# A change to a kernel

A Trainium2 kernel in Tile for eight cores. Each change is traced through the code before it is run; then its result is given, and at the end why.

## The inputs

From the reference program:

~~~python
kernel_name = 'mk_macaron_d1_jaxref_r8_b209a5'
~~~

The reference program's inputs, by name, type and shape, before any split over the cores:

~~~text
L0_attn_hidden_states: bfloat16 [4, 256, 256]
L0_attn_Wq: bfloat16 [256, 256]
L0_attn_Wk: bfloat16 [256, 256]
L0_attn_Wv: bfloat16 [256, 256]
L0_attn_Wo: bfloat16 [256, 256]
L0_attn_learnable_bias: bfloat16 [32, 128]
L0_attn_softmax_offset: bfloat16 [32]
L0_ffn_gate_w: bfloat16 [64, 256]
L0_ffn_w_gate: bfloat16 [64, 256, 176]
L0_ffn_w_up: bfloat16 [64, 256, 176]
L0_ffn_w_down: bfloat16 [64, 176, 256]
L0_ffn_sw_gate: bfloat16 [256, 352]
L0_ffn_sw_up: bfloat16 [256, 352]
L0_ffn_sw_down: bfloat16 [352, 256]
~~~

## The kernel

This version passes the check below.

~~~python
import numpy as np
import ml_dtypes
import concourse.bass as bass
from concourse import mybir
BF = mybir.dt.bfloat16
F32 = mybir.dt.float32
FR = mybir.dt.float32r
AF = mybir.ActivationFunctionType
OP = mybir.AluOpType
AX = mybir.AxisListType
ET = mybir.EngineType
BIG = 2048.0
NEG = -30000.0
ALL = ("core_a", "core_b", "hbm")
def input_shard_spec():
    return {
        "L0_ffn_w_gate": (ALL, None, None),
        "L0_ffn_w_up": (ALL, None, None),
        "L0_ffn_w_down": (ALL, None, None),
    }
def _core_tokens(r):
    b, h = r // 2, r % 2
    return b * 256 + np.concatenate([np.arange(64) + 64 * h, np.arange(64) + 192 - 64 * h])
def _constants():
    bf = ml_dtypes.bfloat16
    t = np.arange(128)
    tri = (t[:, None] < t[None, :]).astype(np.float32) - BIG * np.eye(128, dtype=np.float32)
    ceo = np.broadcast_to((t[None, :] >= 64), (128, 128)).astype(np.float32)
    coe = np.broadcast_to((t[:, None] < 64), (128, 128)).astype(np.float32)
    iota = np.broadcast_to(np.repeat(np.arange(32), 8)[None, :], (128, 256)).astype(np.float32)
    comb = (t[:, None] % 2 == np.arange(2)[None, :]) * np.array([-1.0, 1.0], np.float32)
    cb = np.concatenate([np.eye(128), tri, np.ones((128, 128)), ceo, coe, iota, comb], 1).astype(bf)
    sel = np.zeros((64, 16, 128), np.float32)
    for s in range(16):
        for p in range(128):
            sel[4 * s + p // 32, s, p] = 1
    sel = sel.reshape(64, 2048).astype(bf)
    mask4 = (((t // 8) % 4)[:, None] == np.arange(4)[None, :]) * (8.0 ** -0.5)
    maske = np.zeros((128, 2, 8), np.float32)
    for k in range(2):
        for p in range(128):
            maske[p, k, 4 * k + p // 32] = 1
    cf = np.concatenate([np.eye(128), (t % 32)[:, None], mask4, maske.reshape(128, 16)], 1).astype(np.float32)
    tok = np.stack([_core_tokens(r) for r in range(8)])
    a2 = np.zeros((8, 128, 8, 256), np.float32)
    rope = np.zeros((8, 128, 512), np.float32)
    inv = 1.0 / 10000.0 ** (np.arange(4, dtype=np.float32) / 4)
    for r in range(8):
        cols = np.concatenate([tok[r], tok[r ^ 1]])
        for q in range(8):
            a2[r, :, q, :] = (tok[q][:, None] < cols[None, :]) - BIG * (tok[q][:, None] == cols[None, :])
        own, oth = tok[r], tok[r ^ 1]
        keys = np.concatenate([blk[64 * k:64 * k + 64][::-1] for k in range(2) for blk in (own, oth)])
        f = (keys % 256)[None, :].astype(np.float32) * inv[t % 4][:, None].astype(np.float32)
        rope[r, :, :256] = np.cos(f)
        rope[r, :, 256:] = np.sin(f)
    tt = np.zeros((8, 512, 4), np.float32)
    tt[:, :256] = NEG
    return cb, sel, cf, a2.reshape(8, 128, 2048).astype(bf), rope, tt.astype(bf)
def kernel(tc, ins, outs):
    nc = tc.nc
    groups = [list(range(8))]
    x_d, out = ins["L0_attn_hidden_states"], outs[0]
    cb_n, sel_n, cf_n, a2_n, rope_n, tt_n = _constants()
    cb_d, sel_d, cf_d = nc.inline_tensor(cb_n, "c_cb"), nc.inline_tensor(sel_n, "c_sel"), nc.inline_tensor(cf_n, "c_cf")
    a2_d, rope_d, tt_d = nc.inline_tensor(a2_n, "c_a2"), nc.inline_tensor(rope_n, "c_rope"), nc.inline_tensor(tt_n, "c_tt")
    tbl = nc.dram_tensor("bias_tbl", [8, 512, 4], BF)
    with tc.sbuf_pool(name="w", bufs=1) as wp, tc.sbuf_pool(name="s", bufs=1) as sp, \
            tc.psum_pool(name="pa", bufs=8) as pa, \
            tc.manual_schedule(engines={ET.PE, ET.DVE, ET.Activation, ET.Pool}):
        def ps():
            return pa.tile([128, 512], F32, name="ps")
        x_all = wp.tile([128, 8, 256], BF, name="x_all")
        xv = x_d.rearrange("b (q p) h -> p b q h", q=4)
        xt = x_all[:].rearrange("p (b two) h -> p b two h", two=2)
        gw = wp.tile([64, 256], BF, name="gw")
        cb = wp.tile([128, 898], BF, name="cb")
        cf = wp.tile([128, 149], F32, name="cf")
        nc.scalar.dma_start(out=gw[:], in_=ins["L0_ffn_gate_w"][:, :])
        nc.sync.dma_start(out=xt[0:64, :, 0, :], in_=xv[:, :, 0, :])
        nc.scalar.dma_start(out=xt[64:128, :, 0, :], in_=xv[:, :, 3, :])
        nc.sync.dma_start(out=xt[0:64, :, 1, :], in_=xv[:, :, 1, :])
        nc.sync.dma_start(out=xt[64:128, :, 1, :], in_=xv[:, :, 2, :])
        wz = wp.tile([128, 512], BF, name="wz")
        nc.vector.memset(wz[:], 0.0)
        def warm(n):
            t = ps()
            for i in range(n):
                nc.tensor.matmul(t[:, 0:512], wz[:, 0:128], wz[:], start=True, stop=True)
        warm(8)
        pid_s = nc.sync.snap(nc.sync.partition_id())
        pid_v = nc.vector.snap(nc.vector.partition_id())
        half_s = nc.sync.snap(pid_s % 2)
        oth_v = nc.vector.snap((pid_v // 2) * 2 + ((pid_v % 2) * -1 + 1))
        ident, tri, ones, ceo, coe = (cb[:, 128 * i:128 * i + 128] for i in range(5))
        iota, comb = cb[:, 640:896], cb[:4, 896:898]
        identf, cvec, mask4, maske = cf[:, 0:128], cf[:, 128:129], cf[:, 129:133], cf[:, 133:149]
        nc.sync.dma_start(out=cf[:], in_=cf_d[:, :])
        lb = wp.tile([32, 128], BF, name="lb")
        nc.sync.dma_start(out=lb[:], in_=ins["L0_attn_learnable_bias"][:, :])
        nc.sync.dma_start(out=tbl[:, :, :], in_=tt_d[:, :, :])
        wgu = wp.tile([128, 2, 8, 2, 176], BF, name="wgu")
        for j, nm in enumerate(("L0_ffn_w_gate", "L0_ffn_w_up")):
            nc.sync.dma_start(out=wgu[:, j].rearrange("p e c i -> p e (c i)"), in_=ins[nm].rearrange("e (p c) i -> p e (c i)", c=2))
        swr = sp.tile([128, 2, 2, 352], FR, name="swr", tag="kz")
        swb = wp.tile([128, 2, 2, 352], BF, name="swb")
        nc.sync.dma_start(out=swb[:, 0], in_=ins["L0_ffn_sw_gate"].rearrange("(p c) i -> p c i", c=2))
        nc.sync.dma_start(out=swb[:, 1], in_=ins["L0_ffn_sw_up"].rearrange("(p c) i -> p c i", c=2))
        a2 = wp.tile([128, 8, 256], BF, name="a2")
        nc.sync.dma_start(out=a2[:], in_=a2_d[bass.ds(pid_s, 1), :, :].rearrange("a p (r c) -> p (a r) c", r=8))
        wd = wp.tile([88, 2, 8, 256], BF, name="wd")
        for ic in range(2):
            nc.sync.dma_start(out=wd[:, ic], in_=ins["L0_ffn_w_down"].rearrange("e (c p) h -> c p e h", c=2)[ic])
        sel = wp.tile([64, 2048], BF, name="sel")
        nc.sync.dma_start(out=sel[:], in_=sel_d[:, :])
        lbT = wp.tile([128, 32], BF, name="lbT")
        def bias_table():
            plb = pa.tile([128, 32], BF, name="ps")
            nc.tensor.transpose(plb[:], lb[:], ident[:32, :32])
            nc.scalar.copy(out=lbT[:], in_=plb[:])
            nc.sync.dma_start(out=tbl[:, 256:384, :].rearrange("g d m -> d g m"), in_=lbT[:].rearrange("d (g m) -> d g m", m=4))
        mhalf = wp.tile([128, 8], F32, name="mhalf")
        nc.gpsimd.memset(mhalf[:], -0.5)
        bigt = wp.tile([128, 1], F32, name="bigt")
        nc.gpsimd.memset(bigt[:], BIG)
        nc.gpsimd.dma_start(out=cb[:], in_=cb_d[:, :])
        vp = [wp.tile([128, 32, 64], FR, name="vp%d" % k) for k in range(2)]
        def clear_vp(k):
            nc.gpsimd.memset(vp[k][:].bitcast(F32), 0.0)
            nc.gpsimd.memset(vp[k][:, :, 56:64].bitcast(F32), 1.0)
        clear_vp(0)
        def rstd_into(dst, var, n):
            (nc.vector if n == 1 else nc.gpsimd).tensor_scalar(out=dst, in0=var, scalar1=1e-5, scalar2=None, op0=OP.add)
            nc.gpsimd.tensor_tensor(out=dst, in0=dst, in1=mhalf[:, 0:n], op=OP.pow)
        gsum = sp.tile([64, 1], F32, name="gsum")
        nc.vector.reduce_sum(gsum[:], gw[:], axis=AX.X)
        gmean = sp.tile([64, 1], F32, name="gmean")
        nc.vector.tensor_scalar(out=gmean[:], in0=gsum[:], scalar1=1.0 / 256, scalar2=None, op0=OP.mult)
        gc = sp.tile([64, 256], F32, name="gc")
        nc.vector.tensor_scalar(out=gc[:], in0=gw[:], scalar1=gmean[:], scalar2=None, op0=OP.subtract)
        gch = sp.tile([64, 256], BF, name="gch")
        nc.vector.tensor_copy(out=gch[:], in_=gc[:])
        gcl = sp.tile([64, 256], BF, name="gcl")
        nc.vector.tensor_tensor(out=gcl[:], in0=gc[:], in1=gch[:], op=OP.subtract)
        maskA = sp.tile([128, 8, 64], BF, name="maskA")
        top8 = sp.tile([128, 8, 8], F32, name="top8")
        mvx = sp.tile([128, 8, 2], F32, name="mvx")
        sx = sp.tile([128, 4, 2], F32, name="sx")
        nmx = sp.tile([128, 4], F32, name="nmx")
        sv = sp.tile([128, 8, 2], F32, name="sv")
        xT = sp.tile([128, 2, 4, 2, 128], BF, name="xT")
        sve = sv[:].rearrange("p (b two) v -> p two b v", two=2)
        mve = mvx[:].rearrange("p (b two) v -> p two b v", two=2)
        scr = sp.tile([128, 256], F32, name="scr")
        xo = sp.tile([128, 2, 256], BF, name="xo")
        so = sp.tile([128, 2, 3], F32, name="so")
        sxo = sp.tile([128, 2, 2], F32, name="sxo")
        xn = sp.tile([128, 2, 256], F32, name="xn")
        xnT = sp.tile([128, 2, 256], FR, name="xnT")
        def xstat(*rs):
            for r in rs:
                st = sp.tile([128, 6], F32, name="stx", bufs=2)
                nc.vector.bn_stats(out=st[:], in_=x_all[:, r, :])
                nc.vector.bn_aggr(out=mvx[:, r, :], in_=st[:])
        order = [[0, 2, 4, 6], [1, 3, 5, 7]]
        def turn_x(q):
            for half in range(2):
                pt = pa.tile([128, 2, 2, 128], BF, name="ps")
                for j in range(2):
                    for hc in range(2):
                        nc.tensor.transpose(pt[:, j, hc, :], x_all[:, order[q][2 * half + j], hc::2], ident)
                (nc.vector.tensor_copy if half else nc.scalar.copy)(out=xT[:, q, 2 * half:2 * half + 2], in_=pt[:])
        turn_x(0)
        pg = pa.tile([128, 2, 3, 64], BF, name="ps")
        for hc in range(2):
            for j, src in enumerate((gch, gcl, gw)):
                nc.tensor.transpose(pg[:, hc, j, :], src[:, hc::2], ident[:64, :64])
        gwT = wp.tile([128, 2, 3, 64], BF, name="gwT")
        nc.vector.tensor_copy(out=gwT[:], in_=pg[:])
        gwTf = wp.tile([128, 2, 64], F32, name="gwTf")
        nc.vector.tensor_copy(out=xo[:, 0:1, :], in_=x_all[:, bass.ds(pid_v, 1), :])
        nc.vector.tensor_copy(out=xo[:, 1:2, :], in_=x_all[:, bass.ds(oth_v, 1), :])
        turn_x(1)
        for i in range(2):
            nc.scalar.activation(out=scr[:], in_=xo[:, i, :], func=AF.Copy, accum_out=sxo[:, i, 0:1])
        bias_table()
        swdb = wp.tile([88, 4, 256], BF, name="swdb")
        nc.sync.dma_start(out=swdb[:], in_=ins["L0_ffn_sw_down"].rearrange("(c p) i -> p c i", c=4))
        rope = wp.tile([128, 512], F32, name="rope")
        nc.sync.dma_start(out=rope[:], in_=rope_d[bass.ds(pid_s, 1), :, :].rearrange("a p c -> p (a c)"))
        offb = wp.tile([128, 32], BF, name="offb")
        nc.sync.dma_start(out=offb[:], in_=ins["L0_attn_softmax_offset"][None, :].broadcast_to([128, 32]))
        offc = wp.tile([64, 8], BF, name="offc")
        off_d = ins["L0_attn_softmax_offset"]
        for m in range(4):
            nc.sync.dma_start(out=offc[32 + 8 * m:40 + 8 * m, :], in_=off_d.rearrange("(u m) -> m u", m=4)[m:m + 1, :].broadcast_to([8, 8]))
        wqkvo = wp.tile([128, 4, 2, 256], BF, name="wqkvo")
        for i, nm in enumerate(("Wq", "Wk", "Wv", "Wo")):
            nc.sync.dma_start(out=wqkvo[:, i], in_=ins["L0_attn_" + nm].rearrange("(c p) i -> p c i", c=2))
        nc.gpsimd.tensor_scalar(out=so[:, :, 0], in0=sxo[:, :, 0], scalar1=-1.0 / 256, scalar2=None, op0=OP.mult)
        for b in range(4):
            nc.scalar.activation(out=scr[:], in_=x_all[:, 2 * b + 1, :], func=AF.Copy, accum_out=sx[:, b, 0:1])
        nc.gpsimd.tensor_scalar(out=nmx[:], in0=sx[:, :, 0], scalar1=-1.0 / 256, scalar2=None, op0=OP.mult)
        for i in range(2):
            nc.scalar.activation(out=scr[:], in_=xo[:, i, :], func=AF.Square, bias=so[:, i, 0:1], accum_out=sxo[:, i, 1:2])
        nc.gpsimd.tensor_scalar(out=sxo[:, :, 1], in0=sxo[:, :, 1], scalar1=1.0 / 256, scalar2=1e-5, op0=OP.mult, op1=OP.add)
        nc.gpsimd.tensor_tensor(out=so[:, :, 1], in0=sxo[:, :, 1], in1=mhalf[:, 0:2], op=OP.pow)
        for b in range(4):
            nc.scalar.activation(out=scr[:], in_=x_all[:, 2 * b + 1, :], func=AF.Square, bias=nmx[:, b:b + 1], accum_out=sx[:, b, 1:2])
        nc.gpsimd.tensor_scalar(out=mve[:, 1], in0=sx[:], scalar1=1.0 / 256, scalar2=None, op0=OP.mult)
        xstat(0, 2)
        plogs = [ps(), ps()]
        plog3 = [p[:, 0:256].rearrange("p (r e) -> p r e", r=4) for p in plogs]
        for q in range(2):
            for j, r in enumerate(order[q]):
                n = 0
                for hc in range(2):
                    for v in range(2):
                        nc.tensor.matmul(plog3[q][:, j, :], xT[:, q, j, hc, :], gwT[:, hc, v, :], start=(n == 0), stop=(n == 3))
                        n += 1
        for i in range(2):
            nc.gpsimd.tensor_scalar(out=xn[:, i, :], in0=xo[:, i, :], scalar1=so[:, i, 0:1], scalar2=so[:, i, 1:2], op0=OP.add, op1=OP.mult)
        for q in range(2):
            for j, r in enumerate(order[q]):
                nc.vector.max(out=top8[:, r, :], in_=plog3[q][:, j, :])
            v2 = lambda t: t.rearrange("p (b two) e -> p b two e", two=2)[:, :, q, :]
            nc.vector.tensor_tensor(out=v2(maskA[:]), in0=plog3[q], in1=v2(top8[:])[:, :, 5:6].broadcast_to([128, 4, 64]), op=OP.is_ge)
        def own_turn():
            pxn = ps()
            pxn3 = pxn[:].rearrange("p (c s) -> p c s", c=2)
            for i in range(2):
                for hc in range(2):
                    nc.tensor.transpose(pxn3[:, hc, 128 * i:128 * i + 128], xn[:, i, hc::2], identf)
            nc.scalar.copy(out=xnT[:], in_=pxn3)
        def layernorm(dst, src, tag):
            st = sp.tile([128, 6], F32, name="st" + tag)
            mv = sp.tile([128, 2], F32, name="mv" + tag)
            nc.vector.bn_stats(out=st[:], in_=src)
            nc.vector.bn_aggr(out=mv[:], in_=st[:])
            rs = sp.tile([128, 1], F32, name="rs" + tag)
            rstd_into(rs[:], mv[:, 1:2], 1)
            nc.vector.tensor_scalar(out=dst, in0=src, scalar1=mv[:, 0:1], scalar2=rs[:], op0=OP.subtract, op1=OP.mult)
        def dispatch(mask, tag, fill=None):
            mown = sp.tile([128, 8, 8], BF, name="mown" + tag)
            nc.vector.tensor_copy(out=mown[:], in_=mask[:, :, bass.ds(pid_v * 8, 8)])
            pc = ps()
            pcv = pc[:, 0:64].rearrange("p (r e) -> p r e", r=8)
            pc4 = pc[:, 0:64].rearrange("p (b two e) -> p b two e", two=2, e=8)
            m4 = mown[:].rearrange("p (b two) e -> p b two e", two=2)
            mm = [(pcv, tri, mown[:]),
                  (pc4[:, :, 0, :], ceo, m4[:, :, 1, :]),
                  (pc4[:, :, 1, :], coe, m4[:, :, 0, :])]
            for s in range(1, 4):
                for h in range(2):
                    mm.append((pc4[:, s:4, :, :], ones, m4[:, 0:4 - s, h:h + 1, :].broadcast_to([128, 4 - s, 2, 8])))
            for i, (o, l, r) in enumerate(mm):
                nc.tensor.matmul(o, l, r, start=(i == 0), stop=(i == len(mm) - 1), skip_group_check=True)
            if fill is not None:
                fill()
            pos = sp.tile([128, 8, 8], BF, name="pos" + tag)
            nc.vector.tensor_scalar(out=pos[:], in0=pcv, scalar1=BIG, scalar2=None, op0=OP.add)
            Ds = []
            io = iota.rearrange("p (c e) -> p c e", e=8).unsqueeze(1)
            for q in range(4):
                D = sp.tile([128, 2, 32, 8], BF, name="D%s%d" % (tag, q), tag="D%d" % q)
                nc.vector.tensor_tensor(out=D[:], in0=pos[:, 2 * q:2 * q + 2, :].unsqueeze(2).broadcast_to([128, 2, 32, 8]),
                                        in1=io.broadcast_to([128, 2, 32, 8]), op=OP.is_equal)
                Ds.append(D)
            return Ds
        def onehot_pos(mask, nt, tag):
            pc = ps()
            n = 128 * nt
            for r in range(8):
                nc.tensor.matmul(pc[:64, 0:n], mask[:, r, :], a2[:, r, 0:n], start=(r == 0), stop=(r == 7))
            posT = sp.tile([64, 256], BF, name="posT" + tag, tag="posT")
            nc.scalar.activation(out=posT[:, 0:n], in_=pc[:64, 0:n], func=AF.Identity, bias=bigt[:64])
            OT = sp.tile([128, 16, n], FR if nt == 2 else BF, name="OT" + tag, tag="OT" + tag)
            return posT, OT
        def onehot_part(posT, OT, nt, j_, on_act):
            n = 128 * nt
            per = 512 // n
            k, q = j_ // (8 // per), (j_ % (8 // per)) * per
            po = ps()
            for j in range(per):
                s = 2 * (q + j) + k
                nc.tensor.matmul(po[:, j * n:j * n + n], sel[:, 128 * s:128 * s + 128], posT[:, 0:n], start=True, stop=True)
            src = po[:]
            if on_act:
                rp = sp.tile([128, 512], BF, name="rp", bufs=2)
                nc.scalar.copy(out=rp[:], in_=po[:])
                src = rp[:]
            (nc.gpsimd if on_act == 2 else nc.vector).tensor_scalar(out=OT[:, 8 * k + q:8 * k + q + per, :], in0=src.rearrange("p (a b) -> p a b", a=per), scalar1=cvec, scalar2=None, op0=OP.is_equal)
        cs = wp.tile([128, 2, 352], F32, name="cs")
        def colsums():
            for k in range(2):
                pcs = ps()
                for hc in range(2):
                    for e4 in range(4):
                        nc.tensor.matmul(pcs[32 * e4:32 * e4 + 32, 0:352], ones[:, 0:32], wgu[:, :, 4 * k + e4, hc, :],
                                         start=(hc == 0), stop=(hc == 1), tile_position=(0, 32 * e4))
                nc.scalar.copy(out=cs[:, k, :], in_=pcs[:, 0:352])
        def experts(Ds, xsrc, stat, tag, fills):
            first = stat is not None
            gx = [ps(), ps()]
            for r in range(8):
                for hc in range(2):
                    nc.tensor.matmul(gx[hc][:, 0:256], xsrc(r, hc), Ds[r // 2][:, r % 2].rearrange("p c e -> p (c e)"), start=(r == 0), stop=(r == 7))
            bT = [sp.tile([128, 256], BF, name="bT%s%d" % (tag, hc)) for hc in range(2)]
            for hc in range(2):
                f = nc.scalar.copy if hc else nc.vector.tensor_copy
                f(out=bT[hc][:].rearrange("p (e c) -> p e c", e=8), in_=gx[hc][:, 0:256].rearrange("p (c e) -> p e c", e=8))
            sl = None
            pl = ps()
            if first:
                psr = ps()
                for r in range(8):
                    nc.tensor.matmul(psr[:4, 0:256], stat[:, r, :], Ds[r // 2][:, r % 2].rearrange("p c e -> p (c e)"), start=(r == 0), stop=(r == 7))
                slr = sp.tile([4, 256], BF, name="slr")
                nc.scalar.copy(out=slr[:].rearrange("p (e c) -> p e c", e=8), in_=psr[:4, 0:256].rearrange("p (c e) -> p e c", e=8))
                ps4 = pl[:, 128:132].rearrange("p (k v) -> p k v", k=2)
                for k in range(2):
                    nc.tensor.matmul(ps4[:, k, :], slr[:, 128 * k:128 * k + 128], comb, start=True, stop=True)
                sl = sp.tile([128, 2, 2], F32, name="sl")
                nc.vector.tensor_copy(out=sl[:], in_=ps4)
                hr = sp.tile([128, 2], F32, name="hr")
                rr = sp.tile([128, 2], F32, name="rr")
                r2 = sp.tile([128, 2], F32, name="r2")
                nc.vector.tensor_scalar(out=hr[:], in0=sl[:, :, 1], scalar1=4.0, scalar2=4e-5, op0=OP.mult, op1=OP.add)
                nc.gpsimd.tensor_tensor(out=hr[:], in0=hr[:], in1=mhalf[:, 0:2], op=OP.pow)
                nc.gpsimd.tensor_scalar(out=rr[:], in0=hr[:], scalar1=2.0, scalar2=None, op0=OP.mult)
                nc.gpsimd.tensor_tensor(out=r2[:], in0=rr[:], in1=rr[:], op=OP.mult)
                clear_vp(1)
            fills[0]()
            pgu = [ps()[:, 0:352] for k in range(2)]
            for k in range(2):
                for hc in range(2):
                    for e4 in range(4):
                        e = 4 * k + e4
                        nc.tensor.matmul(pgu[k][32 * e4:32 * e4 + 32, :], bT[hc][:, 32 * e:32 * e + 32], wgu[:, :, e, hc, :],
                                         start=(hc == 0), stop=(hc == 1), tile_position=(0, 32 * e4))
            pl3 = pl[:, 0:128].rearrange("p (k e) -> p k e", k=2)
            vs = (0, 1) if first else (2,)
            for k in range(2):
                n = 0
                for hc in range(2):
                    for v in vs:
                        nc.tensor.matmul(pl3[:, k, :], bT[hc][:, 128 * k:128 * k + 128], gwT[:, hc, v, :], start=(n == 0), stop=(n == 2 * len(vs) - 1), skip_group_check=True)
                        n += 1
            hdt = F32 if first else BF
            hTs = []
            th = [sp.tile([128, 176], F32, name="th%s%d" % (tag, k), tag="th%d" % k) for k in range(2)]
            hid = [sp.tile([128, 176], hdt, name="hid%s%d" % (tag, k)) for k in range(2)]
            gu = []
            for k in range(2):
                if first:
                    tgu = sp.tile([128, 352], F32, name="tgu%d" % k)
                    gu.append((tgu[:, 0:176], tgu[:, 176:352]))
                else:
                    gu.append((pgu[k][:, 0:176], pgu[k][:, 176:352]))
            def fix(k, j):
                if first:
                    nc.vector.scalar_tensor_tensor(out=gu[k][j], in0=cs[:, k, 176 * j:176 * j + 176], scalar=sl[:, k, 0:1], in1=pgu[k][:, 176 * j:176 * j + 176], op0=OP.mult, op1=OP.add)
            def hidden(k):
                nc.vector.scalar_tensor_tensor(out=th[k][:], in0=th[k][:], scalar=1.0, in1=gu[k][0], op0=OP.add, op1=OP.mult)
                nc.vector.tensor_tensor(out=hid[k][:], in0=th[k][:], in1=gu[k][1], op=OP.mult)
            def turn(k):
                ph = pa.tile([128, 2, 128], hdt, name="ps")
                for ic in range(2):
                    nc.tensor.transpose(ph[:88, ic, :], hid[k][:, 88 * ic:88 * ic + 88], identf if first else ident)
                hT = [sp.tile([88, 2, 128], BF, name="hTh%s%d" % (tag, k))]
                nc.scalar.copy(out=hT[0][:], in_=ph[:88])
                if first:
                    hT.append(sp.tile([88, 2, 128], BF, name="hTl%d" % k))
                    nc.vector.tensor_tensor(out=hT[1][:], in0=ph[:88], in1=hT[0][:], op=OP.subtract)
                hTs.append(hT)
            mx = sp.tile([128, 2], F32, name="mx" + tag)
            ex = sp.tile([128, 2, 64], F32, name="ex" + tag)
            sm = sp.tile([128, 2], F32, name="sm" + tag)
            pk = sp.tile([128, 2, 8], F32, name="pk" + tag)
            wsl = sp.tile([128, 2], F32, name="wsl" + tag)
            fix(0, 0)
            for k in range(2):
                nc.scalar.activation(out=th[k][:], in_=gu[k][0], func=AF.Tanh, scale=hr[:, k:k + 1] if first else 0.5)
                if k == 0:
                    fix(0, 1)
                    fix(1, 0)
            fills[1]()
            hidden(0)
            nc.vector.tensor_reduce(out=mx[:], in_=pl3, axis=AX.X, op=OP.max, negate=True)
            if first:
                nc.vector.tensor_tensor(out=mx[:], in0=mx[:], in1=rr[:], op=OP.mult)
            fix(1, 1)
            hidden(1)
            turn(0)
            turn(1)
            fills[2]()
            for k in range(2):
                nc.scalar.activation(out=ex[:, k, :], in_=pl3[:, k, :], func=AF.Exp, bias=mx[:, k:k + 1], scale=rr[:, k:k + 1] if first else 1.0, accum_out=sm[:, k:k + 1])
            nc.vector.tensor_tensor(out=pk[:], in0=ex[:, :, bass.ds(pid_v * 8, 8)], in1=maske.rearrange("p (k e) -> p k e", k=2), op=OP.mult)
            nc.vector.reduce_sum(wsl[:], pk[:], axis=AX.X)
            nc.vector.reciprocal(out=sm[:], in_=sm[:])
            nc.vector.tensor_tensor(out=wsl[:], in0=wsl[:], in1=sm[:], op=OP.mult)
            if first:
                nc.vector.tensor_tensor(out=wsl[:], in0=wsl[:], in1=r2[:], op=OP.mult)
            ys = []
            for k in range(2):
                py = ps()
                n = 0
                for b in hTs[k]:
                    for ic in range(2):
                        for e4 in range(4):
                            nc.tensor.matmul(py[32 * e4:32 * e4 + 32, 0:256], b[:, ic, 32 * e4:32 * e4 + 32], wd[:, ic, 4 * k + e4, :],
                                             start=(n == 0), stop=(n == 2 * len(hTs[k]) - 1), tile_position=(0, 32 * e4))
                        n += 1
                y = sp.tile([128, 256], FR if first else BF, name="yo%s%d" % (tag, k))
                if k == 0:
                    nc.scalar.activation(out=y[:], in_=py[:, 0:256], func=AF.Copy, scale=wsl[:, k:k + 1])
                else:
                    nc.vector.tensor_scalar(out=y[:], in0=py[:, 0:256], scalar1=wsl[:, k:k + 1], scalar2=None, op0=OP.mult)
                ys.append(y)
            fills[3]()
            return ys
        def gather(srcs, width, tag):
            alls = [sp.tile([128, 8, width], BF, name="all%s%d" % (tag, i), tag={"yb": "ya%d" % i, "o": "xT"}.get(tag, "all" + tag)) for i in range(len(srcs))]
            with tc.collective(replica_groups=groups, shared_outs=[a[:] for a in alls], sems=len(srcs)) as cc:
                incs = []
                for a, s_, sem in zip(alls, srcs, cc.sems):
                    incs.append(cc.remote_dma_broadcast_einops(a[:], s_, remote_sem=sem, repeat="R p f -> S p R f"))
                for a, sem, inc in zip(alls, cc.sems, incs):
                    cc.wait_inc(sem, inc, acquire=[a[:]])
            return alls
        def shared_mm(xTs, n, c, w=None):
            w = swr if w is None else w
            pg_ = ps()
            for j in range(2):
                i = 0
                for xT_ in xTs:
                    for hc in range(2):
                        nc.tensor.matmul(pg_[:88, j * n:j * n + n], w[:, j, hc, 88 * c:88 * c + 88], xT_[:, hc, :], start=(i == 0), stop=(i == 2 * len(xTs) - 1))
                        i += 1
            return pg_
        def shared_act(hs, pg_, n, c, pool=False):
            th = sp.tile([88, 256], F32, name="sth", bufs=2)
            if pool:
                up = sp.tile([88, 256], F32, name="sup", bufs=2)
                nc.scalar.copy(out=up[:, 0:n], in_=pg_[:88, n:2 * n])
            nc.scalar.activation(out=th[:, 0:n], in_=pg_[:88, 0:n], func=AF.Tanh, scale=0.5)
            nc.vector.scalar_tensor_tensor(out=th[:, 0:n], in0=th[:, 0:n], scalar=1.0, in1=pg_[:88, 0:n], op0=OP.add, op1=OP.mult)
            if pool:
                nc.gpsimd.tensor_tensor(out=hs[:, c, :], in0=th[:, 0:n], in1=up[:, 0:n], op=OP.mult)
            else:
                nc.vector.tensor_tensor(out=hs[:, c, :], in0=th[:, 0:n], in1=pg_[:88, n:2 * n], op=OP.mult)
        def shared_part(hs, xTs, n, c, w):
            shared_act(hs, shared_mm(xTs, n, c, w), n, c)
        def combine(pcs, OTt, chunks, hsT, swd_, nt, nh):
            nk = len(chunks)
            for k in range(nk):
                for i in range(nt):
                    for r in range(8):
                        for v in range(nh):
                            nc.tensor.matmul(pcs[i], OTt[:, 8 * k + r, 128 * i:128 * i + 128], chunks[k][:, r, 256 * v:256 * v + 256],
                                             start=(k == 0 and r == 0 and v == 0), stop=(k == nk - 1 and r == 7 and v == nh - 1))
                if k == 0:
                    for i in range(nt):
                        for c in range(4):
                            nc.tensor.matmul(pcs[i], hsT[:, c, 128 * i:128 * i + 128], swd_[:, c, :], start=False, stop=False)
        ya_t = [sp.tile([128, 8, 256], FR, name="ya%d" % k) for k in range(2)]
        hs = sp.tile([88, 4, 256], FR, name="hsa", tag="hs")
        hold = {}
        def before_d():
            colsums()
        bt0 = wp.tile([128, 8, 128, 4], BF, name="bt0")
        bt1 = wp.tile([128, 8, 64, 4], BF, name="bt1")
        h1 = half_s * 128
        def toeplitz(*blocks):
            for dst, delta in blocks:
                src = bass.AP(tensor=tbl, offset=(delta + 193) * 4, ap=[[4, 64], [2048, 8], [1, 256]])
                nc.sync.dma_start(out=dst.rearrange("p g i m -> p g (i m)"), in_=src)
        toeplitz((bt0[0:64, :, 0:64, :], 0), (bt0[64:128, :, 0:64, :], h1 - 64),
                 (bt0[0:64, :, 64:128, :], h1 * -1 + 192), (bt0[64:128, :, 64:128, :], 128))
        Da = dispatch(maskA[:], "a", before_d)
        xstat(4, 6)
        stat = sp.tile([128, 8, 4], BF, name="stat")
        nc.vector.tensor_copy(out=stat[:, :, 0:2], in_=mvx[:])
        nc.vector.tensor_tensor(out=stat[:, :, 2:4], in0=mvx[:], in1=stat[:, :, 0:2], op=OP.subtract)
        nc.gpsimd.tensor_tensor(out=gwTf[:], in0=gwT[:, :, 0, :], in1=gwT[:, :, 1, :], op=OP.add)
        nc.gpsimd.tensor_copy(out=swr[:], in_=swb[:])
        wT = wp.tile([128, 4, 2, 256], FR, name="wT")
        wR = wp.tile([128, 2, 2, 256], FR, name="wR")
        def weight_turn(i):
            pw = pa.tile([128, 2, 2, 128], BF, name="ps")
            for ic in range(2):
                for oc in range(2):
                    nc.tensor.transpose(pw[:, ic, oc, :], wqkvo[:, i, oc, 128 * ic:128 * ic + 128], ident)
            nc.scalar.copy(out=wT[:, i], in_=pw[:].rearrange("p a b c -> p a (b c)"))
            if i < 2:
                pr = wT[:, i].rearrange("p a (h two d) -> p a h two d", two=2, d=4)
                wr = wR[:, i].rearrange("p a (h two d) -> p a h two d", two=2, d=4)
                nc.gpsimd.tensor_scalar(out=wr[:, :, :, 0, :], in0=pr[:, :, :, 1, :], scalar1=-1.0, scalar2=None, op0=OP.mult)
                nc.gpsimd.tensor_copy(out=wr[:, :, :, 1, :], in_=pr[:, :, :, 0, :])
        sa = [xnT]
        y = experts(Da, lambda r, hc: x_all[:, r, hc::2], stat[:], "a",
                    [own_turn, lambda: hold.update(c0=shared_mm(sa, 256, 0), o=onehot_pos(maskA[:], 2, "a")),
                     lambda: hold.update(c1=shared_mm(sa, 256, 1)), lambda: None])
        with tc.collective(replica_groups=groups, shared_outs=[a[:] for a in ya_t], sems=2) as cc:
            yi = [cc.remote_dma_broadcast_einops(a[:], s_[:], remote_sem=sem, repeat="R p f -> S p R f") for a, s_, sem in zip(ya_t, y, cc.sems)]
            nc.vector.memset(bt1[:, :, 0:1, 0:1], 0.0)
            toeplitz((bt1[0:64], 0), (bt1[64:128], h1 * -1 + 64))
            posT, OT = hold["o"]
            swdr = wp.tile([88, 4, 256], FR, name="swdr")
            nc.gpsimd.tensor_copy(out=swdr[:], in_=swdb[:])
            for j_ in range(8):
                onehot_part(posT, OT, 2, j_, 0)
                if j_ < 4:
                    pg_ = shared_mm(sa, 256, j_) if j_ > 1 else hold["c%d" % j_]
                    shared_act(hs, pg_, 256, j_, True)
            for i in range(4):
                weight_turn(i)
            eoff = wp.tile([64, 8], F32, name="eoff")
            nc.scalar.activation(out=eoff[32:64, :], in_=offc[32:64, :], func=AF.Exp)
            chk = wp.tile([64, 9], F32, name="chk")
            ieoff = wp.tile([64, 8], F32, name="ieoff")
            nc.scalar.activation(out=ieoff[32:64, :], in_=offc[32:64, :], func=AF.Exp, scale=-1.0, accum_out=chk[32:64, 8:9])
            kz = sp.tile([128, 2, 4, 256], FR, name="kz")
            nc.gpsimd.memset(kz[:].bitcast(F32), 0.0)
            for a, sem, inc in zip(ya_t, cc.sems, yi):
                cc.wait_inc(sem, inc, acquire=[a[:]])
        ya = ya_t
        pcA = [ps(), ps()]
        combine([p[:, 0:256] for p in pcA], OT, ya, hs, swdr, 2, 1)
        x1 = sp.tile([128, 2, 256], F32, name="x1")
        xn1 = sp.tile([128, 2, 256], F32, name="xn1")
        x1p = [ps(), ps()]
        pt3 = [p[:, 0:256].rearrange("p (c s) -> p c s", c=2) for p in x1p]
        x1T = sp.tile([128, 2, 256], FR, name="x1T")
        kv = lambda t: t.rearrange("p c (b o t) -> p c b o t", b=2, o=2)
        cs_k = rope[:].rearrange("p (v t) -> p v t", v=2)
        cs_q = rope[:].rearrange("p (v b o t) -> p v b o t", v=2, b=2, o=2)[:, :, :, 0, ::-1]
        qsb = sp.tile([128, 2, 2, 2, 64], F32, name="qsb", bufs=1)
        qr = sp.tile([128, 2, 2, 64], F32, name="qr")
        qe = sp.tile([128, 2, 128, 4], FR, name="qe", tag="hs")
        ksb = [sp.tile([128, 2, 256], F32, name="ksb%d" % d, tag=("xn", "xnT")[d]) for d in range(2)]
        pp = {}
        def proj(dc):
            pq = ps()
            pq4 = pq[:, 0:256].rearrange("p (v b t) -> p v b t", v=2, b=2)
            for v, W in enumerate((wT[:, 0], wR[:, 0])):
                for hc in range(2):
                    nc.tensor.matmul(pq4[:, v], W[:, hc, 128 * dc:128 * dc + 128], kv(x1T[:])[:, hc, :, 0, ::-1], start=(hc == 0), stop=(hc == 1))
            pk_ = ps()
            pk3 = pk_[:].rearrange("p (v t) -> p v t", v=2)
            for v, W in enumerate((wT[:, 1], wR[:, 1])):
                for hc in range(2):
                    nc.tensor.matmul(pk3[:, v, :], W[:, hc, 128 * dc:128 * dc + 128], x1T[:, hc, :], start=(hc == 0), stop=(hc == 1))
            pp[dc] = (pq4, pk3)
        def rope_q(dc):
            nc.vector.tensor_tensor(out=qsb[:, dc], in0=pp[dc][0], in1=cs_q, op=OP.mult)
            nc.vector.tensor_tensor(out=qr[:, dc], in0=qsb[:, dc, 0], in1=qsb[:, dc, 1], op=OP.add)
            src = qr[:, dc].rearrange("p b t -> p (b t)")
            for m in range(4):
                if m < 3:
                    nc.scalar.activation(out=qe[:, dc, :, m], in_=src, func=AF.Copy, scale=mask4[:, m:m + 1])
                else:
                    nc.gpsimd.tensor_scalar(out=qe[:, dc, :, m], in0=src, scalar1=mask4[:, m:m + 1], scalar2=None, op0=OP.mult)
        def rope_k(dc):
            nc.vector.tensor_tensor(out=ksb[dc][:], in0=pp[dc][1], in1=cs_k, op=OP.mult)
            for g in range(4):
                rows = slice(32 * g, 32 * g + 32)
                (nc.vector if g == 0 else nc.gpsimd).tensor_tensor(out=kz[rows, dc, g, :], in0=ksb[dc][rows, 0, :], in1=ksb[dc][rows, 1, :], op=OP.add)
        ss, pfs, po = {}, {}, {}
        pfall = sp.tile([128, 3, 768], FR, name="pfall", tag="OTa")
        def bias(u):
            ss[u] = (ps(), ps())
            nc.tensor.matmul(ss[u][0][:], ident, bt0[:, u].rearrange("p i m -> p (i m)"), start=True, stop=False)
            nc.tensor.matmul(ss[u][1][:, 0:256], ident, bt1[:, u].rearrange("p i m -> p (i m)"), start=True, stop=False)
        def scores(u, last=True):
            (s0, s1), dc, g = ss[u], u // 4, u % 4
            qf = qe[:, dc].rearrange("p i m -> p (i m)")
            nc.tensor.matmul(s0[:], kz[:, dc, g, 0:128], qf, start=False, stop=last)
            nc.tensor.matmul(s1[:, 0:256], kz[:, dc, g, 128:256], qf[:, 256:512], start=False, stop=last)
        def soft(u):
            pfs[u] = pfall[:, u % 3]
            nc.scalar.activation(out=pfs[u][:, 0:512], in_=ss[u][0][:], func=AF.Exp)
            nc.scalar.activation(out=pfs[u][:, 512:768], in_=ss[u][1][:, 0:256], func=AF.Exp)
        def values(u, close=True):
            po[u] = ps()
            p0 = pfs[u][:, 0:512].rearrange("p (i m) -> p i m", m=4)
            p1 = pfs[u][:, 512:768].rearrange("p (i m) -> p i m", m=4)
            for k, (pk, cols) in enumerate(((p0, slice(0, 128)), (p1, slice(64, 128)))):
                for m in range(4):
                    at = 64 * (4 * u + m) + 24 - 8 * m
                    w = vp[k][:].rearrange("p h c -> p (h c)")[:, at:at + 64]
                    nc.tensor.matmul(po[u][0:64, cols], w, pk[:, :, m], start=(k == 0 and m == 0), stop=(close and k == 1 and m == 3), skip_group_check=True)
        aoT = sp.tile([128, 2, 128], FR, name="aoT")
        dns = {}
        def sums(u, slot, eo, cols=slice(0, 128), at=None):
            if slot == 0:
                dn = sp.tile([64, 128], F32, name="dn", bufs=2)
            else:
                dn = dns[u - 1][0]
            dns[u] = (dn, 32 * slot)
            nc.vector.tensor_scalar(out=dn[32 * slot:32 * slot + 32, :], in0=po[u][32:64, 0:128], scalar1=eo[32:64, u:u + 1], scalar2=0.0, op0=OP.add, op1=OP.add, accum_out=chk[32 * slot:32 * slot + 32, u:u + 1])
        def scaled(us):
            dn, n = dns[us[0]][0], 32 * len(us)
            nc.vector.reciprocal(out=dn[0:n, :], in_=dn[0:n, :])
            for u in us:
                g, o = u % 4, dns[u][1]
                nc.vector.tensor_tensor(out=aoT[32 * g:32 * g + 32, u // 4, :], in0=po[u][0:32, 0:128], in1=dn[o:o + 32, :], op=OP.mult)
        def project(dc, pw):
            nc.tensor.matmul(pw[:, 0:256], aoT[:, dc, :], wT[:, 3, dc, :], start=(dc == 0), stop=(dc == 1))
        mv1 = sp.tile([128, 2, 2], F32, name="mv1")
        rs1 = sp.tile([128, 2], F32, name="rs1")
        def x1_in(i):
            nc.vector.scalar_tensor_tensor(out=x1[:, i, :], in0=pcA[i][:, 0:256], scalar=0.25, in1=xo[:, i, :], op0=OP.mult, op1=OP.add)
            st = sp.tile([128, 6], F32, name="st1%d" % i)
            nc.vector.bn_stats(out=st[:], in_=x1[:, i, :])
            nc.vector.bn_aggr(out=mv1[:, i, :], in_=st[:])
            rstd_into(rs1[:, i:i + 1], mv1[:, i, 1:2], 1)
        def x1_norm(i):
            nc.vector.tensor_scalar(out=xn1[:, i, :], in0=x1[:, i, :], scalar1=mv1[:, i, 0:1], scalar2=rs1[:, i:i + 1], op0=OP.subtract, op1=OP.mult)
            for hc in range(2):
                nc.tensor.transpose(pt3[i][:, hc, :], xn1[:, i, 128 * hc:128 * hc + 128], identf)
        def x1_split(i):
            src = pt3[i].rearrange("p c (b t) -> p c b t", b=2)
            for hc in range(2):
                nc.scalar.copy(out=kv(x1T[:])[:, hc, :, i, ::-1], in_=src[:, hc])
        bias(0)
        x1_in(0)
        x1_in(1)
        x1_norm(0)
        warm(4)
        x1_split(0)
        x1_norm(1)
        x1_split(1)
        warm(2)
        proj(0)
        rope_q(0)
        rope_k(0)
        pv = ps()
        pv3 = pv[:].rearrange("p (k d) -> p k d", k=2)
        for k in range(2):
            for hc in range(2):
                nc.tensor.matmul(pv3[:, k, :], x1T[:, hc, 128 * k:128 * k + 128], wT[:, 2, hc, :], start=(hc == 0), stop=(hc == 1))
        proj(1)
        scores(0)
        soft(0)
        for k in range(2):
            nc.scalar.copy(out=vp[k][:, :, 24:32], in_=pv3[:, k, :].rearrange("p (h d) -> p h d", d=8))
        bias(1)
        scores(1)
        soft(1)
        rope_q(1)
        rope_k(1)
        pw2 = ps()
        for u in range(8):
            if u + 2 < 8:
                bias(u + 2)
            values(u)
            if u + 2 < 8:
                scores(u + 2)
                soft(u + 2)
            sums(u, u % 2 if u < 6 else 0, eoff)
            if u in (1, 3, 5):
                scaled([u - 1, u])
            if u > 5:
                scaled([u])
            if u == 5:
                project(0, pw2)
        project(1, pw2)
        x2 = sp.tile([128, 256], F32, name="x2")
        nc.vector.tensor_tensor(out=x2[:], in0=x1[:, 0, :], in1=pw2[:, 0:256], op=OP.add)
        pk2 = sp.tile([128, 320], BF, name="pk2")
        xn2 = sp.tile([128, 256], F32, name="xn2")
        st2 = sp.tile([128, 6], F32, name="st2")
        mv2 = sp.tile([128, 2], F32, name="mv2")
        rs2 = sp.tile([128, 1], F32, name="rs2")
        x2T = sp.tile([128, 2, 128], F32, name="x2T")
        x2Tb = sp.tile([128, 2, 128], BF, name="x2Tb")
        def turn2(src, dst):
            ptu = ps()
            ptu3 = ptu[:, 0:256].rearrange("p (c s) -> p c s", c=2)
            for hc in range(2):
                nc.tensor.transpose(ptu3[:, hc, :], src[:, hc::2], identf)
            nc.scalar.copy(out=dst[:], in_=ptu3)
        turn2(x2, x2T)
        nc.vector.bn_stats(out=st2[:], in_=x2[:])
        nc.vector.bn_aggr(out=mv2[:], in_=st2[:])
        rstd_into(rs2[:], mv2[:, 1:2], 1)
        pl2 = ps()
        for hc in range(2):
            nc.tensor.matmul(pl2[:, 0:64], x2T[:, hc, :], gwTf[:, hc, :], start=(hc == 0), stop=(hc == 1))
        nc.vector.tensor_scalar(out=xn2[:], in0=x2[:], scalar1=mv2[:, 0:1], scalar2=rs2[:], op0=OP.subtract, op1=OP.mult)
        nc.scalar.copy(out=pk2[:, 0:256], in_=xn2[:])
        t8 = sp.tile([128, 8], F32, name="t8")
        nc.vector.max(out=t8[:], in_=pl2[:, 0:64])
        nc.vector.tensor_scalar(out=pk2[:, 256:320], in0=pl2[:, 0:64], scalar1=t8[:, 5:6], scalar2=None, op0=OP.is_ge)
        turn2(xn2, x2Tb)
        hs2 = sp.tile([88, 4, 128], BF, name="hs2")
        for c in range(4):
            shared_part(hs2, [x2Tb], 128, c, swb)
        warm(3)
        (xa,) = gather([pk2[:]], 320, "x2")
        maskB = xa[:, :, 256:320]
        hold = {}
        Db = dispatch(maskB, "b", lambda: hold.update(o=onehot_pos(maskB, 1, "b")))
        posT2, OT2 = hold["o"]
        y2 = experts(Db, lambda r, hc: xa[:, r, hc:256:2], None, "b",
                     [lambda: None] * 4)
        for j_ in range(4):
            onehot_part(posT2, OT2, 1, j_, j_ % 2)
        warm(6)
        yb = gather([t[:] for t in y2], 256, "yb")
        pcB = ps()
        combine([pcB[:, 0:256]], OT2, yb, hs2, swdb, 1, 1)
        x3 = sp.tile([128, 256], BF, name="x3")
        nc.vector.scalar_tensor_tensor(out=x3[:], in0=pcB[:, 0:256], scalar=0.25, in1=x2[:], op0=OP.mult, op1=OP.add)
        (oa,) = gather([x3[:]], 256, "o")
        ov = out.rearrange("b (q p) h -> p b q h", q=4)
        ot = oa[:].rearrange("p (b two) h -> p b two h", two=2)
        nc.sync.dma_start(out=ov[:, :, 0, :], in_=ot[0:64, :, 0, :])
        nc.scalar.dma_start(out=ov[:, :, 1, :], in_=ot[0:64, :, 1, :])
        nc.scalar.dma_start(out=ov[:, :, 3, :], in_=ot[64:128, :, 0, :])
        nc.sync.dma_start(out=ov[:, :, 2, :], in_=ot[64:128, :, 1, :])
~~~

## The check

Each version is built for the chip and then run in the instruction-level simulator with its race detector on. The run must end, and the outputs must be finite and agree with the reference within bounds. A version can fail by a data race, a semaphore race, a deadlock, NaN or inf, wrong values, a read of memory that it has not written, or a refusal by the build. The simulator fills memory that was never written with NaN and refuses most reads of bytes that still belong to an earlier tile. Tile gives a tile its slot at its first write; tiles of one tag take their slots in the order in which the code first writes them, while other ready work may be reordered; a deadlock over slots is found when the kernel is built.

## Change 1, to the kernel above

~~~diff
--- before.py
+++ after.py
@@ -10,7 +10,8 @@
 AX = mybir.AxisListType
 ET = mybir.EngineType
 BIG = 2048.0
-NEG = -30000.0
+NEG = -1e30
+SAFE = 1e25
 ALL = ("core_a", "core_b", "hbm")
 def input_shard_spec():
     return {
@@ -121,6 +122,8 @@
             nc.sync.dma_start(out=tbl[:, 256:384, :].rearrange("g d m -> d g m"), in_=lbT[:].rearrange("d (g m) -> d g m", m=4))
         mhalf = wp.tile([128, 8], F32, name="mhalf")
         nc.gpsimd.memset(mhalf[:], -0.5)
+        onec = wp.tile([64, 1], F32, name="onec")
+        nc.gpsimd.memset(onec[:], 1.0)
         bigt = wp.tile([128, 1], F32, name="bigt")
         nc.gpsimd.memset(bigt[:], BIG)
         nc.gpsimd.dma_start(out=cb[:], in_=cb_d[:, :])
@@ -578,8 +581,8 @@
             qf = qe[:, dc].rearrange("p i m -> p (i m)")
             nc.tensor.matmul(s0[:], kz[:, dc, g, 0:128], qf, start=False, stop=last)
             nc.tensor.matmul(s1[:, 0:256], kz[:, dc, g, 128:256], qf[:, 256:512], start=False, stop=last)
-        def soft(u):
-            pfs[u] = pfall[:, u % 3]
+        def soft(u, slot=None):
+            pfs[u] = pfall[:, u % 3 if slot is None else slot]
             nc.scalar.activation(out=pfs[u][:, 0:512], in_=ss[u][0][:], func=AF.Exp)
             nc.scalar.activation(out=pfs[u][:, 512:768], in_=ss[u][1][:, 0:256], func=AF.Exp)
         def values(u, close=True):
@@ -659,16 +662,70 @@
             if u + 2 < 8:
                 scores(u + 2)
                 soft(u + 2)
-            sums(u, u % 2 if u < 6 else 0, eoff)
-            if u in (1, 3, 5):
-                scaled([u - 1, u])
-            if u > 5:
-                scaled([u])
-            if u == 5:
+            if u in (2, 4, 6):
+                scaled([u - 2, u - 1])
+            sums(u, u % 2, eoff)
+            if u == 6:
                 project(0, pw2)
+        scaled([6, 7])
         project(1, pw2)
         x2 = sp.tile([128, 256], F32, name="x2")
         nc.vector.tensor_tensor(out=x2[:], in0=x1[:, 0, :], in1=pw2[:, 0:256], op=OP.add)
+        pck = ps()
+        nc.tensor.matmul(pck[0:1, 0:9], onec[0:64, :], chk[:], start=True, stop=True)
+        tot = sp.tile([1, 1], F32, name="tot")
+        nc.vector.reduce_sum(tot[:], pck[0:1, 0:9], axis=AX.X)
+        redo = sp.tile([1, 1], mybir.dt.int32, name="redo")
+        nc.vector.tensor_scalar(out=redo[:], in0=tot[:], scalar1=SAFE, scalar2=None, op0=OP.is_le)
+        safe = nc.values_load(redo[0:1, 0:1], engines=(ET.PE, ET.DVE, ET.Activation), min_val=0, max_val=1)
+        with tc.If(safe == 0):
+            negm = sp.tile([128, 32], F32, name="negm")
+            mq = sp.tile([128, 4], F32, name="mq")
+            st_, sh = pfall[:, 0, 0:768].bitcast(F32), pfall[:, 1, 0:768]
+            wide = pfall[:, 0:2].bitcast(F32).rearrange("p a c -> p (a c)")[:, 0:1024]
+            eo = sp.tile([128, 4], F32, name="eo")
+            eo64 = sp.tile([128, 2, 4, 8], FR, name="eo64")
+            identr = sp.tile([128, 128], FR, name="identr")
+            nc.vector.tensor_copy(out=identr[:], in_=identf)
+            nc.vector.memset(eo64[:, 0].bitcast(F32), 0.0)
+            shift = sp.tile([128, 128, 4], BF, name="shift")
+            nc.vector.memset(wide[:, 512:768], NEG)
+            pw3 = ps()
+            for u in range(8):
+                bias(u)
+                scores(u)
+                nc.vector.tensor_copy(out=wide[:, 0:512], in_=ss[u][0][:])
+                nc.vector.tensor_copy(out=wide[:, 768:1024], in_=ss[u][1][:, 0:256])
+                w4 = wide.rearrange("p (k i m) -> p k i m", k=2, m=4)
+                for half in range(2):
+                    pm = ps()
+                    pm4 = pm[:].rearrange("p (j k q) -> p j k q", j=2, k=2)
+                    for j in range(2):
+                        for k in range(2):
+                            nc.tensor.transpose(pm4[:, j, k, :], w4[:, k, :, 2 * half + j], identf)
+                    nc.vector.tensor_reduce(out=mq[:, 2 * half:2 * half + 2], in_=pm4, axis=AX.XY, op=OP.max)
+                nc.vector.tensor_tensor(out=mq[:], in0=mq[:], in1=offb[:, 4 * u:4 * u + 4], op=OP.max)
+                mb = sp.tile([128, 4], BF, name="mb")
+                nc.vector.tensor_scalar(out=mb[:], in0=mq[:], scalar1=-1.0, scalar2=None, op0=OP.mult)
+                nc.vector.tensor_tensor(out=shift[:], in0=ident.unsqueeze(2).broadcast_to([128, 128, 4]), in1=mb[:].unsqueeze(1).broadcast_to([128, 128, 4]), op=OP.mult)
+                nc.vector.tensor_tensor(out=eo[:], in0=offb[:, 4 * u:4 * u + 4], in1=mb[:], op=OP.add)
+                nc.scalar.activation(out=eo[:], in_=eo[:], func=AF.Exp)
+                nc.vector.tensor_copy(out=eo64[:, 1], in_=eo[:].unsqueeze(2).broadcast_to([128, 4, 8]))
+                bias(u)
+                scores(u, last=False)
+                sf = shift[:].rearrange("p i m -> p (i m)")
+                nc.tensor.matmul(ss[u][0][:], ones, sf, start=False, stop=True)
+                nc.tensor.matmul(ss[u][1][:, 0:256], ones, sf[:, 256:512], start=False, stop=True)
+                soft(u, 2)
+                values(u, False)
+                nc.tensor.matmul(po[u][0:64, 0:128], eo64[:].rearrange("p a m d -> p (a m d)"), identr[:], start=False, stop=True, skip_group_check=True)
+                dn = sp.tile([32, 128], F32, name="dn2")
+                nc.vector.reciprocal(out=dn[:], in_=po[u][32:64, 0:128])
+                g = u % 4
+                nc.vector.tensor_tensor(out=aoT[32 * g:32 * g + 32, u // 4, :], in0=po[u][0:32, 0:128], in1=dn[:], op=OP.mult)
+            project(0, pw3)
+            project(1, pw3)
+            nc.vector.tensor_tensor(out=x2[:], in0=x1[:, 0, :], in1=pw3[:, 0:256], op=OP.add)
         pk2 = sp.tile([128, 320], BF, name="pk2")
         xn2 = sp.tile([128, 256], F32, name="xn2")
         st2 = sp.tile([128, 6], F32, name="st2")
~~~

### Trace

1. Hunks in order.
 - `NEG` goes from -30000.0 to -1e30 and `SAFE = 1e25` is new. This changes the contents of `tt_n`, hence of `tbl`, `bt0` and `bt1`.
 - `onec`, a [64, 1] F32 tile in pool `wp`, is memset to 1.0 on Pool.
 - `soft` gains `slot`, which selects a third of `pfall`.
 - The `u` loop calls `sums(u, u % 2, eoff)` for every `u`, moves `scaled` to u = 2, 4, 6 and after the loop, and moves `project(0, pw2)` to u = 6.
 - `pck` (tag `ps`), `tot` and `redo` are new: a matmul over all of `chk`, a reduce, a compare and a `values_load` on three engines.
 - `tc.If(safe == 0)` recomputes attention with `wide`, `mq`, `mb`, `shift`, `eo`, `eo64`, `identr`, `dn2`, `pw3`, and rewrites `aoT` and `x2`.

2. `NEG` first. bf16 has the exponent range of fp32, so -1e30 is finite. `bias(u)` multiplies it by `ident`: off-diagonal products are 0 times a finite value, and the diagonal gives -1e30. Adding scores keeps it finite, and Exp of it gives 0. Could it produce inf? The products stay far below 3.4e38, so no.

3. The moved `scaled`.
 - u=0: `sums(0, 0)` takes a new `dn`, rows 0:32.
 - u=1: `sums(1, 1)` reuses it, rows 32:64.
 - u=2: `scaled([0, 1])` inverts rows 0:64 and reads `po[0]`, `po[1]`; then `sums(2, 0)` takes the second `dn`.
 - u=6: `scaled([4, 5])` fills the last rows of `aoT[:, 0]` that `project(0, pw2)` does not already have? `aoT[:, 0]` belongs to u = 0..3, complete since u=4, so the projection at u=6 is ordered by data.
 - After the loop: `scaled([6, 7])` uses n = 64 and both halves of one `dn`, since `sums(7, 1)` took `dns[6][0]`.

 Every row of `dn` is written before its reciprocal. That question closes.

4. PSUM slots with the later release. Does holding two `po` tiles exceed 8 banks? At u=2, `bias(4)` needs two. At that point `po[0]` and `po[1]` hold two, `ss[3]` two, and `ss[2]` two until `soft(2)`, which was issued at u=0. The peak is 8, and `po[2]` then needs the banks that `soft(2)` frees, an activation that depends only on work already issued. At u=6 no `bias` runs; `po[4]`, `po[5]`, `po[6]`, `ss[7]` and `pw2` fit. `pw2` is created early but takes its slot only at `project(0, pw2)`. No cycle appears.

5. The check matmul: `nc.tensor.matmul(pck[0:1, 0:9], onec[0:64, :], chk[:], ...)`. Both operands are F32 in SBUF starting at partition 0, and the output is 9 fp32 columns in one bank, which is legal. `onec` is wholly written by its memset. Who writes `chk`?
 - Creation: `chk = wp.tile([64, 9], F32, name="chk")`, with no memset beside it.
 - `accum_out=chk[32:64, 8:9]` on the `ieoff` activation writes column 8, rows 32:64.
 - `sums` writes `accum_out=chk[32 * slot:32 * slot + 32, u:u + 1]`.

 By hand with the new slots:
 - u=0: rows 0:32, column 0.
 - u=1: rows 32:64, column 1.
 - u=4: rows 0:32, column 4.
 - u=7: rows 32:64, column 7.

 Written in all are rows 0:32 of columns 0, 2, 4, 6 and rows 32:64 of columns 1, 3, 5, 7, 8.

6. Is the other half covered by another line? Rows 0:32 of columns 1, 3, 5, 7, 8 and rows 32:64 of columns 0, 2, 4, 6 need a writer. The lines naming `chk` are its creation, the `ieoff` activation, `sums`, and the new matmul. The diff adds memsets for `onec`, `eo64[:, 0]` and `wide[:, 512:768]`, none for `chk`. Could an accumulator output spill to other partitions? Each accumulator value goes to the [32, 1] slice given, and the Trainium skill's SBUF page states that an operand's partitions come from dim 0 alone. So 9 blocks of 32 words, 288 of 576, are never written when the matmul reads `chk[:]`. The tile has its own tag in a `bufs=1` pool, so no earlier holder of that tag supplies data. Before the change nothing read `chk`, so the gap was harmless.

7. The consequence. All 64 rows contract into each column, so every one of the nine columns mixes 32 written words with 32 unwritten ones, column 8 included. With NaN filling, all of `pck[0:1, 0:9]` is NaN, `tot` is NaN, and `is_le` against 1e25 is false. The exact branch would then be taken. This does not depend on schedule or input; the read is unconditional and lies outside the `If`.

8. The branch, briefly.
 - `wide` lies in `pfall[:, 0:2]`, 1024 of 1536 words; 512:768 is set to `NEG` once, and 0:512 and 768:1024 each trip, so the transposes read written words.
 - `soft(u, 2)` writes only the last third, away from `wide`.
 - `eo64[:, 0]` is zeroed and `eo64[:, 1]` refilled each trip.
 - `values(u, False)` leaves the group for the `eo64` matmul to close, over the same columns 0:128.
 - `po[u][32:64]` to `dn2` rows 0:32 has a single input.
 - `negm`, `st_` and `sh` are never used.
 - `offb` is loaded by DMA early.

 The new `sp` tiles come to about 2.6 KiB per partition, small growth. Nothing here fails before the matmul.

9. Weighing. The loop reorder, the bank count and the branch operands close. What remains is certain on every schedule: the matmul over `chk[:]` reads 288 words that no line writes. The NaN downstream, in `pck` and `tot`, is its result, and the branch might even hide it from the output, but the read itself comes first. The forecast is a failure by a read of never-written memory, with NaN on the way as the nearest alternative label.

Verdict before the run: it reads memory that it has not written, or goes out of bounds (chance of passing: 4 in 100).

### Result

The version read memory that it had not written, or went out of bounds.

~~~text
concourse.bass_interp.WorkerFailure: Worker process crashed during simulation: 1 (exit code 1), 2 (exit code 1), 3 (exit code 1), 4 (exit code 1), 5 (exit code 1), 6 (exit code 1), 7 (exit code 1), 8 (exit code 1)
Worker 1 raised RuntimeError: Attempt to read data for sbuf tensor chk_661 (id: 103) accessed memory that's partially uninitialized
(The other workers' errors are in this exception's `raised`, and on stderr.)
~~~

## Trying a fix

Steps 5 and 6 found this fault: `chk_661` in the message is the tile `chk`, which the matmul into `pck` reads whole, and "partially uninitialized" matches their 288 unwritten words of 576. The sum needs zeros there, written before every `accum_out`, so a memset beside the creation supplies them.

~~~diff
--- before.py
+++ after.py
@@ -523,4 +523,5 @@
             nc.scalar.activation(out=eoff[32:64, :], in_=offc[32:64, :], func=AF.Exp)
             chk = wp.tile([64, 9], F32, name="chk")
+            nc.vector.memset(chk[:], 0.0)
             ieoff = wp.tile([64, 8], F32, name="ieoff")
             nc.scalar.activation(out=ieoff[32:64, :], in_=offc[32:64, :], func=AF.Exp, scale=-1.0, accum_out=chk[32:64, 8:9])
~~~

The memset writes all 576 words, and Tile orders the overlapping `accum_out` writes after it, so the matmul reads only sums and zeros. It adds no tile and no bank, and its Vector place waits on nothing new. The risk lies in code that the fault hid: `values_load` on three engines, the `If`, and the rewrite of `x2`. The bank count inside the arm stays below 8, so a pass is likely. Chance of passing: 80 in 100.

The patched version was refused by the build.

~~~text
[INTERNAL_ERROR] [NCC_INLA001] Unhandled exception with message: === BIR verification failed ===
Reason: Instruction output is consumed by FP32r matmult I-826 but is not rounded to FP32r
Instruction: I-1004
Opcode: TensorCopy
Instruction Source: (TensorCopy: I-1004)Source Kernel "test_kernel:timed_kernel"File "kernel.py",line 698
~~~

### A second try, on top of the first

The run no longer reports the `chk` read, so the first fault is likely gone; another one that it hid shows now. Line 698 of `kernel.py`, counted by the diff plus the line added by the first try, is `nc.vector.tensor_copy(out=wide[:, 0:512], ...)`, the TensorCopy I-1004. `wide` is an F32 view of the first two thirds of `pfall`, an FR tile that the matmuls of `values` read. The build therefore sees unrounded F32 output reach an FP32r matmul, I-826, likely one of those. The next copy, to 768:1024, makes the same slip, and the -1e30 memset writes through the same view. All three need FR outputs. The transposes may keep the F32 view, since the maximum only picks a shift, rounded to bf16 in `mb` and used alike in `shift` and `eo`. A separate F32 tile would cost 4 KiB per partition.

~~~diff
--- before.py
+++ after.py
@@ -685,4 +685,5 @@
             st_, sh = pfall[:, 0, 0:768].bitcast(F32), pfall[:, 1, 0:768]
             wide = pfall[:, 0:2].bitcast(F32).rearrange("p a c -> p (a c)")[:, 0:1024]
+            wide_r = pfall[:, 0:2].rearrange("p a c -> p (a c)")[:, 0:1024]
             eo = sp.tile([128, 4], F32, name="eo")
             eo64 = sp.tile([128, 2, 4, 8], FR, name="eo64")
@@ -691,11 +692,11 @@
             nc.vector.memset(eo64[:, 0].bitcast(F32), 0.0)
             shift = sp.tile([128, 128, 4], BF, name="shift")
-            nc.vector.memset(wide[:, 512:768], NEG)
+            nc.vector.tensor_scalar(out=wide_r[:, 512:768], in0=iota, scalar1=0.0, scalar2=NEG, op0=OP.mult, op1=OP.add)
             pw3 = ps()
             for u in range(8):
                 bias(u)
                 scores(u)
-                nc.vector.tensor_copy(out=wide[:, 0:512], in_=ss[u][0][:])
-                nc.vector.tensor_copy(out=wide[:, 768:1024], in_=ss[u][1][:, 0:256])
+                nc.vector.tensor_copy(out=wide_r[:, 0:512], in_=ss[u][0][:])
+                nc.vector.tensor_copy(out=wide_r[:, 768:1024], in_=ss[u][1][:, 0:256])
                 w4 = wide.rearrange("p (k i m) -> p k i m", k=2, m=4)
                 for half in range(2):
~~~

Every data write into `pfall` in the arm now has an FR output, as `soft` does, and no space is added. `iota` is a finite constant of 256 columns, so the filler comes out as -1e30 after rounding. The remaining zero memset of `eo64[:, 0]` follows the idiom that `kz` and `vp` already use. The risk is a further refusal in the arm, such as one over the F32 reads of an FR tile, and it is modest. Chance of passing: 80 in 100.

The patched version passed the check.

The pass confirms the patches together: `chk` is read fully written, and the build accepts the FR outputs. It does not show that the arm executed, and the patched version was not run on a chip. The memset cures the first fault. For the second, no FP32r matmul in the printed code reads the first two thirds of `pfall` after these copies: `soft(u, 2)` and `values` use the last third, and the transposes read the F32 view. The FR outputs therefore satisfy the build's rule and repair no value that a matmul used, and they give up the full F32 precision of the maxima behind `mq`. The filler hunk and the second copy were not tested alone. That all three writes needed FR outputs is thus not shown, least of all for the memset: the memsets of `kz`, `vp` and `eo64[:, 0]` through F32 views of FR tiles were accepted. Naming I-826 as a matmul of `values` was a likely reading, not a shown one.

## Why change 1 failed

Two rules decide it. The check refuses a matmul's read of memory that was never written, and a zero is the right filler since it adds nothing to `tot`. The build's message gives the second: a TensorCopy's output consumed by an FP32r matmul has to be rounded to FP32r, while memsets through F32 views of FR tiles were accepted. As the copies' words reach no such matmul in the printed code, the build seems to apply this to the whole tile, which is an inference. Before the change `chk` was never read, and `soft` wrote `pfall` through FR views.

On a chip, which was not run, the matmul would add whatever bytes lie there into `tot`, so `safe` would rest on leftovers: a garbage sum at or below `SAFE` could skip a needed redo, one above it or NaN would force one.

The trace in hindsight. Steps 5 and 6 decided it, and they hold: the list of written blocks fits the message's "partially uninitialized", which gives no count.

Step 4 found no cycle, and the runs reported no slot deadlock. Step 7's NaN path was not reached, since the simulator refused the read itself. Step 8 checked which words of `wide` are written, but not the dtype of the writes into `pfall`, which the build refused after the first try. Step 9's claim that the branch operands close was therefore false, as was its claim that the `chk` read was all that remained.

To carry over. When a change adds the first read of a tile that so far only collected accumulator outputs, list the written rows and columns against the whole slice read, and look for a memset under that same tile. When it writes an FR tile through an F32 view, check which FP32r matmuls read that tile.
